# First level of the Pool reduction of the product tiles moved to accumulating DMAs, with the Pool schedule rearranged around them

A Trainium2 kernel in raw Bass, reviewed for correctness before it was run.

## The reference

~~~python
import numpy as np
import jax
import jax.numpy as jnp
def _softmax(x, axis=-1):
    return jax.nn.softmax(x, axis=axis)
def _gelu(x):
    return jax.nn.gelu(x, approximate=True)
def _silu(x):
    return jax.nn.silu(x)
def _sigmoid(x):
    return jax.nn.sigmoid(x)
def _layernorm(x, axis=-1, eps=1e-05):
    m = jnp.mean(x, axis=axis, keepdims=True)
    v = jnp.var(x, axis=axis, keepdims=True)
    return (x - m) / jnp.sqrt(v + eps)
def _scatter_add(tgt, idx, src, axis=0):
    return tgt.at[idx].add(src)
def _segment_sum(src, seg, n):
    return jax.ops.segment_sum(src, seg, n)
kernel_name = 'mk_dlrm_tower_d1_rec_r8_28813f'
def setup_inputs(seed: int=0):
    np.random.seed(seed)
    _w = jnp.asarray
    def _rec_inputs():
        import jax
        import jax.numpy as jnp
        _tk = jax.random.key(seed)
        dense_ctx = jax.random.normal(jax.random.fold_in(_tk, 190), (512, 16), jnp.float32)
        ids = jnp.stack([jax.random.randint(jax.random.fold_in(_tk, 200 + f), (512,), 0, v, jnp.int32) for f, v in enumerate([125000, 1250, 12500, 12500, 12500, 12500, 1250, 1250, 125000, 1000, 1250, 1250, 1000, 125000, 125000, 125000, 1250, 1250, 125000, 125000, 1250, 12500, 1000, 12500, 12500, 1250, 1000, 1000, 1000, 1250, 1000, 1000])], axis=1)
        tbl_0 = 0.05 * jax.random.normal(jax.random.fold_in(_tk, 500 + 0), (125000, 32), jnp.float32)
        tbl_1 = 0.05 * jax.random.normal(jax.random.fold_in(_tk, 500 + 1), (1250, 32), jnp.float32)
        tbl_2 = 0.05 * jax.random.normal(jax.random.fold_in(_tk, 500 + 2), (12500, 32), jnp.float32)
        tbl_3 = 0.05 * jax.random.normal(jax.random.fold_in(_tk, 500 + 3), (12500, 32), jnp.float32)
        tbl_4 = 0.05 * jax.random.normal(jax.random.fold_in(_tk, 500 + 4), (12500, 32), jnp.float32)
        tbl_5 = 0.05 * jax.random.normal(jax.random.fold_in(_tk, 500 + 5), (12500, 32), jnp.float32)
        tbl_6 = 0.05 * jax.random.normal(jax.random.fold_in(_tk, 500 + 6), (1250, 32), jnp.float32)
        tbl_7 = 0.05 * jax.random.normal(jax.random.fold_in(_tk, 500 + 7), (1250, 32), jnp.float32)
        tbl_8 = 0.05 * jax.random.normal(jax.random.fold_in(_tk, 500 + 8), (125000, 32), jnp.float32)
        tbl_9 = 0.05 * jax.random.normal(jax.random.fold_in(_tk, 500 + 9), (1000, 32), jnp.float32)
        tbl_10 = 0.05 * jax.random.normal(jax.random.fold_in(_tk, 500 + 10), (1250, 32), jnp.float32)
        tbl_11 = 0.05 * jax.random.normal(jax.random.fold_in(_tk, 500 + 11), (1250, 32), jnp.float32)
        tbl_12 = 0.05 * jax.random.normal(jax.random.fold_in(_tk, 500 + 12), (1000, 32), jnp.float32)
        tbl_13 = 0.05 * jax.random.normal(jax.random.fold_in(_tk, 500 + 13), (125000, 32), jnp.float32)
        tbl_14 = 0.05 * jax.random.normal(jax.random.fold_in(_tk, 500 + 14), (125000, 32), jnp.float32)
        tbl_15 = 0.05 * jax.random.normal(jax.random.fold_in(_tk, 500 + 15), (125000, 32), jnp.float32)
        tbl_16 = 0.05 * jax.random.normal(jax.random.fold_in(_tk, 500 + 16), (1250, 32), jnp.float32)
        tbl_17 = 0.05 * jax.random.normal(jax.random.fold_in(_tk, 500 + 17), (1250, 32), jnp.float32)
        tbl_18 = 0.05 * jax.random.normal(jax.random.fold_in(_tk, 500 + 18), (125000, 32), jnp.float32)
        tbl_19 = 0.05 * jax.random.normal(jax.random.fold_in(_tk, 500 + 19), (125000, 32), jnp.float32)
        tbl_20 = 0.05 * jax.random.normal(jax.random.fold_in(_tk, 500 + 20), (1250, 32), jnp.float32)
        tbl_21 = 0.05 * jax.random.normal(jax.random.fold_in(_tk, 500 + 21), (12500, 32), jnp.float32)
        tbl_22 = 0.05 * jax.random.normal(jax.random.fold_in(_tk, 500 + 22), (1000, 32), jnp.float32)
        tbl_23 = 0.05 * jax.random.normal(jax.random.fold_in(_tk, 500 + 23), (12500, 32), jnp.float32)
        tbl_24 = 0.05 * jax.random.normal(jax.random.fold_in(_tk, 500 + 24), (12500, 32), jnp.float32)
        tbl_25 = 0.05 * jax.random.normal(jax.random.fold_in(_tk, 500 + 25), (1250, 32), jnp.float32)
        tbl_26 = 0.05 * jax.random.normal(jax.random.fold_in(_tk, 500 + 26), (1000, 32), jnp.float32)
        tbl_27 = 0.05 * jax.random.normal(jax.random.fold_in(_tk, 500 + 27), (1000, 32), jnp.float32)
        tbl_28 = 0.05 * jax.random.normal(jax.random.fold_in(_tk, 500 + 28), (1000, 32), jnp.float32)
        tbl_29 = 0.05 * jax.random.normal(jax.random.fold_in(_tk, 500 + 29), (1250, 32), jnp.float32)
        tbl_30 = 0.05 * jax.random.normal(jax.random.fold_in(_tk, 500 + 30), (1000, 32), jnp.float32)
        tbl_31 = 0.05 * jax.random.normal(jax.random.fold_in(_tk, 500 + 31), (1000, 32), jnp.float32)
        _rk = jax.random.fold_in(_tk, 7)
        W_top1 = 0.0606339 * jax.random.normal(jax.random.fold_in(_tk, 801), (272, 512), jnp.float32)
        W_top2 = 0.0441942 * jax.random.normal(jax.random.fold_in(_tk, 802), (512, 256), jnp.float32)
        W_top3 = 0.0625 * jax.random.normal(jax.random.fold_in(_tk, 803), (256, 1), jnp.float32)
        b_top1 = jnp.zeros((512,), jnp.float32)
        b_top2 = jnp.zeros((256,), jnp.float32)
        return (dense_ctx, ids, tbl_0, tbl_1, tbl_2, tbl_3, tbl_4, tbl_5, tbl_6, tbl_7, tbl_8, tbl_9, tbl_10, tbl_11, tbl_12, tbl_13, tbl_14, tbl_15, tbl_16, tbl_17, tbl_18, tbl_19, tbl_20, tbl_21, tbl_22, tbl_23, tbl_24, tbl_25, tbl_26, tbl_27, tbl_28, tbl_29, tbl_30, tbl_31, W_top1, b_top1, W_top2, b_top2, W_top3)
    dense_ctx, ids, tbl_0, tbl_1, tbl_2, tbl_3, tbl_4, tbl_5, tbl_6, tbl_7, tbl_8, tbl_9, tbl_10, tbl_11, tbl_12, tbl_13, tbl_14, tbl_15, tbl_16, tbl_17, tbl_18, tbl_19, tbl_20, tbl_21, tbl_22, tbl_23, tbl_24, tbl_25, tbl_26, tbl_27, tbl_28, tbl_29, tbl_30, tbl_31, W_top1, b_top1, W_top2, b_top2, W_top3 = _rec_inputs()
    def _L0_rec_setup():
        import jax, jax.numpy as jnp
        import numpy as np
        B, F, D = (512, 32, 32)
        LAYER_SIZE = [128, 128]
        def _cin_forward(inputs, filters):
            x0 = inputs
            prev = inputs
            outs = []
            for W in filters:
                z = jnp.einsum('bhd,bmd->bhmd', x0, prev)
                b, h, m, d = z.shape
                z = z.reshape(b, h * m, d)
                cur = jnp.einsum('bpd,pn->bnd', z, W[0])
                cur = jax.nn.relu(cur)
                prev = cur
                outs.append(cur)
            result = jnp.concatenate(outs, axis=1)
            return jnp.sum(result, axis=-1)
        key = jax.random.key(seed)
        k1, k2, k3 = jax.random.split(key, 3)
        inputs = jax.random.normal(k1, (B, F, D), dtype=jnp.float32)
        field_nums = [F] + LAYER_SIZE
        filter_0 = jax.random.normal(k2, (1, field_nums[0] * field_nums[0], field_nums[1]), dtype=jnp.float32) * 0.05
        filter_1 = jax.random.normal(k3, (1, field_nums[0] * field_nums[1], field_nums[2]), dtype=jnp.float32) * 0.05
        return {'inputs': inputs, 'filter_0': filter_0, 'filter_1': filter_1}
    _L0_rec_all = _L0_rec_setup()
    _L0_rec_in = {k: v for k, v in _L0_rec_all.items() if k in ('filter_0', 'filter_1')}
    del _L0_rec_all
    return {'dense_ctx': dense_ctx, 'ids': ids, 'tbl_0': tbl_0, 'tbl_1': tbl_1, 'tbl_2': tbl_2, 'tbl_3': tbl_3, 'tbl_4': tbl_4, 'tbl_5': tbl_5, 'tbl_6': tbl_6, 'tbl_7': tbl_7, 'tbl_8': tbl_8, 'tbl_9': tbl_9, 'tbl_10': tbl_10, 'tbl_11': tbl_11, 'tbl_12': tbl_12, 'tbl_13': tbl_13, 'tbl_14': tbl_14, 'tbl_15': tbl_15, 'tbl_16': tbl_16, 'tbl_17': tbl_17, 'tbl_18': tbl_18, 'tbl_19': tbl_19, 'tbl_20': tbl_20, 'tbl_21': tbl_21, 'tbl_22': tbl_22, 'tbl_23': tbl_23, 'tbl_24': tbl_24, 'tbl_25': tbl_25, 'tbl_26': tbl_26, 'tbl_27': tbl_27, 'tbl_28': tbl_28, 'tbl_29': tbl_29, 'tbl_30': tbl_30, 'tbl_31': tbl_31, 'W_top1': W_top1, 'b_top1': b_top1, 'W_top2': W_top2, 'b_top2': b_top2, 'W_top3': W_top3, 'L0_rec_filter_0': _L0_rec_in['filter_0'], 'L0_rec_filter_1': _L0_rec_in['filter_1']}
def reference(dense_ctx, ids, tbl_0, tbl_1, tbl_2, tbl_3, tbl_4, tbl_5, tbl_6, tbl_7, tbl_8, tbl_9, tbl_10, tbl_11, tbl_12, tbl_13, tbl_14, tbl_15, tbl_16, tbl_17, tbl_18, tbl_19, tbl_20, tbl_21, tbl_22, tbl_23, tbl_24, tbl_25, tbl_26, tbl_27, tbl_28, tbl_29, tbl_30, tbl_31, W_top1, b_top1, W_top2, b_top2, W_top3, L0_rec_filter_0, L0_rec_filter_1):
    import jax
    import jax.numpy as jnp
    def _L0_rec_ref(inputs, filter_0, filter_1):
        import jax, jax.numpy as jnp
        import numpy as np
        B, F, D = (512, 32, 32)
        LAYER_SIZE = [128, 128]
        def _cin_forward(inputs, filters):
            x0 = inputs
            prev = inputs
            outs = []
            for W in filters:
                z = jnp.einsum('bhd,bmd->bhmd', x0, prev)
                b, h, m, d = z.shape
                z = z.reshape(b, h * m, d)
                cur = jnp.einsum('bpd,pn->bnd', z, W[0])
                cur = jax.nn.relu(cur)
                prev = cur
                outs.append(cur)
            result = jnp.concatenate(outs, axis=1)
            return jnp.sum(result, axis=-1)
        return _cin_forward(inputs, (filter_0, filter_1))
    e = jnp.stack([tbl_0[ids[:, 0]], tbl_1[ids[:, 1]], tbl_2[ids[:, 2]], tbl_3[ids[:, 3]], tbl_4[ids[:, 4]], tbl_5[ids[:, 5]], tbl_6[ids[:, 6]], tbl_7[ids[:, 7]], tbl_8[ids[:, 8]], tbl_9[ids[:, 9]], tbl_10[ids[:, 10]], tbl_11[ids[:, 11]], tbl_12[ids[:, 12]], tbl_13[ids[:, 13]], tbl_14[ids[:, 14]], tbl_15[ids[:, 15]], tbl_16[ids[:, 16]], tbl_17[ids[:, 17]], tbl_18[ids[:, 18]], tbl_19[ids[:, 19]], tbl_20[ids[:, 20]], tbl_21[ids[:, 21]], tbl_22[ids[:, 22]], tbl_23[ids[:, 23]], tbl_24[ids[:, 24]], tbl_25[ids[:, 25]], tbl_26[ids[:, 26]], tbl_27[ids[:, 27]], tbl_28[ids[:, 28]], tbl_29[ids[:, 29]], tbl_30[ids[:, 30]], tbl_31[ids[:, 31]]], axis=1)
    z = _L0_rec_ref(e, L0_rec_filter_0, L0_rec_filter_1)
    z = z.reshape(z.shape[0], -1)
    h = jnp.concatenate([z, dense_ctx], axis=1)
    h = jnp.maximum(h @ W_top1 + b_top1, 0.0)
    h = jnp.maximum(h @ W_top2 + b_top2, 0.0)
    y = h @ W_top3
    return y
_drawn_inputs = setup_inputs
def setup_inputs(seed=0):
    import zlib
    import numpy as np
    out = dict(_drawn_inputs(seed))
    spreads = {'b_top1': (0.0, 0.446), 'b_top2': (0.0, 0.432)}
    factors = {'tbl_0': 5.965,
     'tbl_1': 5.947,
     'tbl_2': 6.225,
     'tbl_3': 6.167,
     'tbl_4': 6.127,
     'tbl_5': 5.935,
     'tbl_6': 6.407,
     'tbl_7': 6.16,
     'tbl_8': 6.054,
     'tbl_9': 6.237,
     'tbl_10': 6.054,
     'tbl_11': 6.005,
     'tbl_12': 5.876,
     'tbl_13': 5.636,
     'tbl_14': 6.067,
     'tbl_15': 6.033,
     'tbl_16': 6.167,
     'tbl_17': 5.793,
     'tbl_18': 5.944,
     'tbl_19': 6.348,
     'tbl_20': 5.824,
     'tbl_21': 5.998,
     'tbl_22': 6.138,
     'tbl_23': 5.684,
     'tbl_24': 6.014,
     'tbl_25': 6.185,
     'tbl_26': 5.808,
     'tbl_27': 6.257,
     'tbl_28': 6.252,
     'tbl_29': 6.417,
     'tbl_30': 6.376,
     'tbl_31': 6.322,
     'L0_rec_filter_1': 8.0}
    for name, (base, spread) in spreads.items():
        noise = np.random.default_rng([zlib.crc32(name.encode()), seed]).standard_normal(out[name].shape)
        drawn = base * np.exp(spread * noise) if base else spread * noise
        out[name] = jnp.asarray(drawn.astype(out[name].dtype))
    for name, factor in factors.items():
        out[name] = (out[name] * factor).astype(out[name].dtype)
    return out
~~~

## The kernel before

This version passed the check below.

Parts that the change does not touch are left out, as marked.

~~~python
from contextlib import ExitStack
import concourse.bass as bass
from concourse import mybir
FP32 = mybir.dt.float32
FP32R = mybir.dt.float32r
INT32 = mybir.dt.int32
ALU = mybir.AluOpType
ACT = mybir.ActivationFunctionType
B, F, D = 512, 32, 32
N1 = N2 = 128
DENSE, H1, H2 = 16, 512, 256
P = 128
BLOCKS = B // P
DC = 4
COLS = DC * P
CPB = D // DC
CHUNKS = BLOCKS * CPB
HG = COLS // N2
GROUPS = F // HG
EACH = GROUPS // 2
SHIFTS = F // 2
COPIES = P // F
UNROLL = 2
CPAIRS = DC // 2
TREE = 3
LEFTS = 2
STEPS = 5
SPLIT = (1, 2)
DVE_PAIR = {0: (1,), 4: (0, 2), 8: (3,), 12: (4,)}
PAIR_ORDER = [step for steps in DVE_PAIR.values() for step in steps]
ACT_PAIR_HIGH = {5: 1, 13: 2}
ACT_HIGH16, DVE_LOW16 = 9, 16
PE_PRODUCT = {17: 1, 19: 3, 22: 0, 23: 4, 24: 2}
PRODUCT_ORDER = list(PE_PRODUCT.values())
FIRST_PAIRS = [1, 0, 2, 3, 4]
FIRST_ORDER = [1, 2, 3, 4, 0]
ACT_HIGH, DVE_LOW, DVE_SUM = 25, 28, 0
ACT_X0 = 21
ACT_X4 = 29
ACT_TURN, PE_TURN, ACT_TURNED = 1, 7, 9
ACT_LEFT, DVE_TOTAL, DVE_FOLD = 20, 24, 28
DVE_Z1_HALF, DVE_Z1, DVE_Z2, PE_Z2, ACT_Z2 = 8, 12, 16, 22, 25
LAST_TABLES = 6
WARM_UP = 16
def dlrm_tower(nc, ids, tables, w0_ab, w0_ba, w0_half, w1, w_top1, b_top1, w_top2, b_top2, w_top3, dense_t,
               identity, parity, x0_dram, out):
    ctx = ExitStack()
    with ctx:
        def sb(name, shape, dt=FP32):
            return ctx.enter_context(nc.sbuf_tensor(name, shape, dt))
        def sem(name):
            return ctx.enter_context(nc.semaphore(name))
        ident = sb("ident", [P, P])
        ids_sb = sb("ids_sb", [P, BLOCKS, F], INT32)
        ids_next = sb("ids_next", [P, F], INT32)
        rows_next = sb("rows_next", [P, F, D])
        rows = sb("rows", [P, BLOCKS, F, D])
        x0 = [sb(f"x0_{i}", [P, F, DC]) for i in range(2)]
        turn_in = sb("turn_in", [P, DC * F])
        turned = sb("turned", [P, P])
        x4 = [sb(f"x4_{i}", [P, COLS]) for i in range(2)]
        shifts = [sb(f"shifts_{i}", [P, STEPS, COLS]) for i in range(2)]
        pair = [sb(f"pair_{i}", [P, COLS]) for i in range(STEPS - 1)]
        pair_high = {step: sb(f"pair_high_{step}", [P, COLS], FP32R) for step in SPLIT}
        pair_low = {step: sb(f"pair_low_{step}", [P, COLS], FP32R) for step in SPLIT}
        pair16 = sb("pair16", [P, COLS])
        pair16_hl = sb("pair16_hl", [P, COLS], FP32R)
        w0_sb = sb("w0_sb", [P, STEPS - 1, N1])
        w0_t = sb("w0_t", [P, STEPS - 1, N1])
        w0_high = sb("w0_high", [P, len(SPLIT), N1], FP32R)
        w0_low = sb("w0_low", [P, len(SPLIT), N1], FP32R)
        w0_half_sb = sb("w0_half_sb", [P, N1])
        w0_half_r = sb("w0_half_r", [P, N1], FP32R)
        w0_half_hl = sb("w0_half_hl", [P, N1], FP32R)
        parity_sb = sb("parity_sb", [P, 2])
        w1_sb = sb("w1_sb", [P, F, N2])
        w1_high = sb("w1_high", [P, F * N2], FP32R)
        w1_low = sb("w1_low", [P, F * N2], FP32R)
        cur_high = [sb(f"cur_high_{i}", [P, COLS], FP32R) for i in range(2)]
        cur_low = [sb(f"cur_low_{i}", [P, COLS], FP32R) for i in range(2)]
        sum1 = sb("sum1", [P, BLOCKS, DC, P])
        acc = sb("acc", [P, 4, 2, N2])
        parts = [[sb(f"parts_{i}{j}", [P, EACH * HG * N2]) for j in range(2)] for i in range(2)]
        half = sb("half", [P, 1024 + 512])
        sum2 = sb("sum2", [P, BLOCKS, DC, N2])
        wt1 = sb("wt1", [P, 2, H1])
        wt1_dense = sb("wt1_dense", [DENSE, H1])
        wt2 = sb("wt2", [P, H1 // P, H2])
        wt3 = sb("wt3", [P, H2 // P])
        bt1 = sb("bt1", [P, H1 // P])
        bt2 = sb("bt2", [P, H2 // P])
        dense_sb = sb("dense_sb", [DENSE, B])
        z1 = sb("z1", [P, B])
        free = w1_sb[:].rearrange("p h n -> p (h n)")
        a1 = free[:, 0:H1 // P * B].rearrange("p (k b) -> p k b", b=B)
        a2 = free[:, H1 // P * B:(H1 + H2) // P * B].rearrange("p (k b) -> p k b", b=B)
        z1_half = free[:, (H1 + H2) // P * B:][:, 0:BLOCKS * 2 * P].rearrange("p (k h b) -> p k h b", k=BLOCKS, h=2)
        lefts = free[:, 0:LEFTS * DC * 2 * N2].rearrange("p (i t l n) -> p i t l n", i=LEFTS, t=DC, l=2)
        left = [lefts[:, i, :, :, :] for i in range(LEFTS)]
        z2, y_sb = pair[1], pair[0][0:1, 0:B]
        z2_half = free[:, H1 // P * B:(H1 + H2) // P * B].rearrange("p (k t n) -> p k t n", k=BLOCKS, t=2)
        z2_rows = rows_next[:].rearrange("p f d -> p (f d)")[:, 0:BLOCKS * N2].rearrange("p (k n) -> p k n", n=N2)
        first_x0 = parts[0][0][:, 0:DC * (F + SHIFTS)].rearrange("p (d f) -> p d f", d=DC)
        last_total = parts[0][0][:, 0:DC * N2]
        first_wide = [parts[1][i // 4][:, i % 4 * COLS:(i % 4 + 1) * COLS] for i in range(1 + STEPS)]
        def first_fields(step):
            first_field, field_step = (0, 0) if step < 0 else (SHIFTS, 0) if step == 0 else ((step - 1) * COPIES, 1)
            src = first_x0[:, 0, first_field:]
            return bass.AP(src.tensor, src.offset,
                           [[EACH * HG * N2, P], [F + SHIFTS, DC], [1, F], [field_step, COPIES]])
        def spread_out(step):
            return first_wide[1 + step].rearrange("p (d f i) -> p d f i", d=DC, f=F)
        bank = [ctx.enter_context(nc.psum_tensor(f"bank{i}", [P, COLS], FP32)) for i in range(8)]
# ... lines 114 to 132 left out
        first_gathered = [sem("first_gathered"), sem("last_gathered")]
        gathered = sem("gathered")
        ids_moved = sem("ids_moved")
        rows_ready = sem("rows_ready")
        x0_ready = sem("x0_ready")
        turn_ready = sem("turn_ready")
        transposed = sem("transposed")
        turned_ready = sem("turned_ready")
        written = sem("written")
        loaded = sem("loaded")
        x4_loaded = sem("x4_loaded")
        x4_ready = sem("x4_ready")
        paired = sem("paired")
        pair_high_done = sem("pair_high_done")
        pair_low_done = sem("pair_low_done")
        high16 = sem("high16")
        low16 = sem("low16")
        multiplied = sem("multiplied")
        cur_high_ready = sem("cur_high_ready")
        cur_low_ready = sem("cur_low_ready")
        summed = sem("summed")
        for_dve = sem("for_dve")
        for_act = sem("for_act")
        mac = sem("mac")
        act_prod = sem("act_prod")
        tree = sem("tree")
        left_copied = sem("left_copied")
        left_free = sem("left_free")
        folded = sem("folded")
        last_tree = sem("last_tree")
        z1_step = sem("z1_step")
        z2_step = sem("z2_step")
        z2_turned = sem("z2_turned")
        z2_ready = sem("z2_ready")
        top_product = sem("top_product")
        top_relu = sem("top_relu")
        y_ready = sem("y_ready")
        y_out = sem("y_out")
        block = ctx.enter_context(nc.Block())
        MACS = HG * EACH
        PAIRS = CHUNKS * CPAIRS
        WRITES, LOADS = 2, STEPS
        def wait(eng, semaphore, value):
            if not isinstance(value, int) or value > 0:
                eng.wait_ge(semaphore, value)
        def block_of(chunk):
            if isinstance(chunk, int):
                return chunk // CPB
            return (chunk >> (CPB.bit_length() - 1)).with_bounds(min_val=0, max_val=BLOCKS - 1)
        def in_block(chunk):
            if isinstance(chunk, int):
                return chunk % CPB
            return (chunk & (CPB - 1)).with_bounds(min_val=0, max_val=CPB - 1)
        def products_before(chunk, step):
            if isinstance(chunk, int) and chunk < 2:
                return (chunk - 1) * STEPS + STEPS
            return (chunk - 1) * STEPS + PRODUCT_ORDER.index(step) + 1
        def body_loop(eng, body):
            body(0, True, False)
# ... lines 192 to 195 left out
        def _(sp):
# ... lines 197 to 210 left out
            def shift_through_dram(c, u):
# ... lines 212 to 218 left out
                sp.wait_ge(written, c * (WRITES * 16))
                def load(dst, first_field, field_step, done):
                    src = bass.AP(to.tensor, to.offset + first_field * COLS,
                                  [[COLS, F], [field_step * COLS, COPIES], [1, COLS]])
                    sp.dma_start(dst, src).then_inc(done, 16)
                load(x4[u][:], 0, 0, x4_loaded)
                wait(sp, loaded, (c - 1) * (LOADS * 16))
                load(shifts[u][:, 0, :], SHIFTS, 0, loaded)
                for step in range(1, STEPS):
                    load(shifts[u][:, step, :], (step - 1) * COPIES, 1, loaded)
            shift_through_dram(1, 1)
            def body(first_chunk, first, last):
                for u in range(UNROLL):
                    if not last:
                        shift_through_dram(first_chunk + u + 2, u)
            body_loop(sp, body)
            sp.wait_ge(y_ready, 1)
            sp.dma_start(out.rearrange("b o -> o b"), y_sb).then_inc(y_out, 16)
            sp.wait_ge(y_out, 16)
        @block.gpsimd
        def _(pool):
            pool.wait_ge(ids_in, 16)
            for f in range(F):
                nc.gpsimd.indirect_dma_start(
                    out=rows[:, 0, f, :], out_offset=None, in_=tables[f],
                    in_offset=bass.IndirectOffsetOnAxis(ids_sb[:, 0, f:f + 1], 0)).then_inc(
                        first_gathered[f >= F - LAST_TABLES], 16)
            def sum_parts(chunk, pair_no, t):
                tile = pair_no * 2 + t % 2
                src, width, at = parts[t // 2 % 2][t % 2], EACH * HG * N2 // 2, 0
                if t % 2 == 0:
                    pool.wait_ge(act_prod, (pair_no + 1) * (2 * EACH))
                    pool.wait_ge(mac, (pair_no + 1) * (2 * MACS))
                for level in range(TREE):
                    if level > 0:
                        pool.wait_ge(tree, tile * TREE + level)
                    if level == TREE - 1:
                        dst = left[t // DC % LEFTS][:, t % DC, :, :].rearrange("p l n -> p (l n)")
                        if t % DC == 0:
                            pool.wait_ge(left_free, chunk + 1)
                    else:
                        dst = half[:, at:at + width]
                    nc.gpsimd.tensor_tensor(dst, src[:, 0:width], src[:, width:2 * width],
                                            ALU.add).then_inc(tree, 1)
                    src, at, width = dst, at + width, width // 2
            def pair_lows(c, which):
                for i in which:
                    step = SPLIT[i]
                    pool.wait_ge(pair_high_done, (c - 1) * len(SPLIT) + i + 1)
                    pool.wait_ge(multiplied, products_before(c, step))
                    nc.gpsimd.tensor_tensor(pair_low[step][:], pair[step - 1][:], pair_high[step][:].bitcast(FP32),
                                            ALU.subtract).then_inc(pair_low_done, 1)
            tiles = CPB * DC
            rows_at = tiles - 2 * DC - 7
            EARLY = F * (tiles - 1 - rows_at) // tiles
            late = {t: [] for t in range(tiles)}
            for f in range(EARLY, F):
                late[(f - EARLY) * (rows_at - 1) // (F - EARLY)].append(f)
            for f in range(EARLY):
                late[rows_at + 1 + f * (tiles - 1 - rows_at) // EARLY].append(f)
            def gather(f):
                nc.gpsimd.indirect_dma_start(
                    out=rows_next[:, f, :], out_offset=None, in_=tables[f],
                    in_offset=bass.IndirectOffsetOnAxis(ids_next[:, f:f + 1], 0)).then_inc(gathered, 16)
            def fetch_ids(k):
                nc.gpsimd.tensor_copy(ids_next[:], ids_sb[:, bass.ds(k, 1), :].rearrange(
                    "p o f -> p (o f)")).then_inc(ids_moved, 1)
                pool.wait_ge(ids_moved, k)
            def block_body(k, next_block, one_after):
                for t in range(tiles if next_block else tiles - 1):
                    if t % DC == DC - 1 and (next_block or t < tiles - DC - 1):
                        pair_lows(k * CPB + t // DC + 2, (0,))
                    if t % DC == 0 and (next_block or t < tiles - DC):
                        pair_lows(k * CPB + t // DC + 1, range(1, len(SPLIT)))
                    sum_parts(k * CPB + t // DC, k * (tiles // 2) + t // 2, t)
                    if next_block and t == rows_at:
                        pool.wait_ge(gathered, (k + 1) * (F * 16))
                        nc.gpsimd.tensor_copy(
                            rows[:, bass.ds(k + 1, 1), :, :].rearrange("p o f d -> p (o f d)"),
                            rows_next[:].rearrange("p f d -> p (f d)")).then_inc(rows_ready, 1)
                        if one_after:
                            fetch_ids(k + 2)
                            pool.wait_ge(rows_ready, k + 2)
                    if (next_block and t < rows_at) or (one_after and t > rows_at):
                        for f in late[t]:
                            gather(f)
            pool.wait_ge(first_gathered[0], (F - LAST_TABLES) * 16)
            pool.wait_ge(first_gathered[1], LAST_TABLES * 16)
            nc.gpsimd.memset(half[:, 0:1], 0.0).then_inc(rows_ready, 1)
            fetch_ids(1)
            for f in range(EARLY):
                gather(f)
            pair_lows(1, (0,))
            with pool.Fori(0, BLOCKS - 2) as k:
                block_body(k, True, True)
            block_body(BLOCKS - 2, True, False)
            block_body(BLOCKS - 1, False, False)
        def rows_of(c):
            return rows[:, bass.ds(block_of(c), 1), :, bass.ds(in_block(c) * DC, DC)].rearrange("p o f d -> p (o f) d")
        def act_x0_waits(act, c):
            wait(act, act_prod, (c - 1) * (2 * EACH * CPAIRS))
            wait(act, mac, (c - 1) * (2 * MACS * CPAIRS))
        def act_x0(act, c, u):
            nc.scalar.copy(x0[u][:], rows_of(c)).then_inc(x0_ready, 1)
        def act_turn_waits(act, c):
            act.wait_ge(rows_ready, block_of(c) + 1)
            wait(act, transposed, c - 1)
        def act_turn(act, c):
            nc.scalar.copy(turn_in[:].rearrange("p (f d) -> p f d", d=DC), rows_of(c)).then_inc(turn_ready, 1)
        def act_turned(act, c):
# ... lines 329 to 336 left out
        def act_left(act, c, u, pairs_before):
            act.wait_ge(tree, (c + 1) * (DC * TREE))
            act.wait_ge(paired, pairs_before)
            nc.scalar.copy(x4_bank[:].rearrange("p (t n) -> p t n", t=DC),
                           left[u][:, :, 0, :]).then_inc(left_copied, 1)
        def act_pair_high(act, c, step):
            act.wait_ge(paired, c * STEPS + PAIR_ORDER.index(step) + 1)
# ... lines 344 to 349 left out
        def act_high(act, c, u):
            act.wait_ge(multiplied, (c + 1) * STEPS)
            wait(act, for_dve, (c - 1) * (2 * EACH * CPAIRS))
            nc.scalar.activation(cur_high[u][:], cur_bank[:], ACT.Relu).then_inc(cur_high_ready, 1)
        def act_spread(step):
            nc.scalar.copy(spread_out(step), first_fields(step)).then_inc(act_wide, 1)
        @block.scalar
        def _(act):
            act.wait_ge(w0_in, 5 * 16)
            nc.scalar.copy(w0_half_r[:], w0_half_sb[:]).then_inc(w0_half_high, 1)
            act.wait_ge(w0_done, 1)
            nc.scalar.copy(w0_high[:], w0_sb[:, SPLIT[0] - 1:SPLIT[-1], :]).then_inc(w0_high_done, 1)
            act.wait_ge(w1_in, 16)
            nc.scalar.copy(w1_high[:], w1_sb[:].rearrange("m h n -> m (h n)")).then_inc(w1_high_done, 1)
# ... lines 364 to 376 left out
            def body(first_chunk, first, last):
                for u in range(UNROLL):
                    c = first_chunk + u
                    for q in range(CPAIRS):
                        pair_no = c * CPAIRS + q
                        if q == 0:
                            act.wait_ge(x0_ready, c + 1)
                        for e in range(EACH):
                            for ab in range(2):
                                slot = q * 2 * GROUPS + 4 * e + ab
                                if slot == ACT_X0 and not (last and u == UNROLL - 1):
                                    act_x0_waits(act, c + 1)
                                if slot == ACT_TURN and not last:
                                    act_turn_waits(act, c + 2)
                                if e == 0:
                                    wait(act, tree, (pair_no - 2) * (2 * TREE) + ab * TREE + 1)
                                act.wait_ge(for_act, (pair_no * EACH + e) * 2 + ab + 1)
                                for i in range(HG):
                                    h, at = 2 * e * HG + i, (e * HG + i) * N2
                                    ins = nc.scalar.activation(
                                        parts[q][ab][:, at:at + N2], act_bank[ab][:, i * N2:(i + 1) * N2],
                                        ACT.Copy, scale=x0[u][:, h, 2 * q + ab:2 * q + ab + 1])
                                ins.then_inc(act_prod, 1)
                                if slot == ACT_X0 and not (last and u == UNROLL - 1):
                                    act_x0(act, c + 1, 1 - u)
                                if slot in ACT_PAIR_HIGH and not (last and u == UNROLL - 1):
                                    act_pair_high(act, c + 1, ACT_PAIR_HIGH[slot])
                                if slot == ACT_HIGH16 and not (last and u == UNROLL - 1):
                                    act_high16(act, c + 1)
                                if slot == ACT_HIGH and not (last and u == UNROLL - 1):
# ... lines 407 to 433 left out
        def dve_pair(dve, c, u, step):
# ... lines 435 to 447 left out
            else:
                wait(dve, multiplied, products_before(c, step))
                if step in SPLIT:
                    wait(dve, pair_low_done, (c - 2) * len(SPLIT) + SPLIT.index(step) + 1)
                dst = pair[step - 1]
            nc.vector.tensor_tensor(dst[:], fields, shifted, ALU.mult).then_inc(paired, 1)
        def dve_low16(dve, c):
            dve.wait_ge(high16, c + 1)
            nc.vector.tensor_tensor(pair16_hl[P // 2:, :], pair16[P // 2:, :], pair16_hl[P // 2:, :].bitcast(FP32),
                                    ALU.subtract).then_inc(low16, 1)
        def dve_low(dve, c, u):
            dve.wait_ge(cur_high_ready, c + 1)
            wait(dve, for_dve, (c - 1) * (2 * EACH * CPAIRS))
            nc.vector.scalar_tensor_tensor(
                out=cur_low[u][:], in0=cur_bank[:], scalar=0.0, in1=cur_high[u][:].bitcast(FP32),
                op0=ALU.max, op1=ALU.subtract).then_inc(cur_low_ready, 1)
        def dve_sum(dve, c):
            s1 = sum1[:, bass.ds(block_of(c), 1), :, :].rearrange("p o d b -> p (o d b)")
            wait(dve, summed, c)
            nc.vector.scalar_tensor_tensor(
                out=s1, in0=cur_bank[:], scalar=0.0, in1=s1, op0=ALU.max, op1=ALU.add).then_inc(summed, 1)
        def dve_z2(dve, first_block, end_block):
            dve.wait_ge(folded, end_block * CPB)
            n = slice(first_block, end_block)
            nc.vector.tensor_tensor(z2_half[:, n, :, :], sum2[:, n, 0:2, :], sum2[:, n, 2:4, :],
                                    ALU.add).then_inc(z2_step, 1)
            dve.wait_ge(z2_step, 1 if first_block == 0 else 3)
            nc.vector.tensor_tensor(z2_rows[:, n, :], z2_half[:, n, 0, :], z2_half[:, n, 1, :],
                                    ALU.add).then_inc(z2_step, 1)
        def dve_total(dve, c, u):
            dve.wait_ge(left_copied, c + 1)
            half_total = x4_bank[:].rearrange("p (t n) -> p t n", t=DC)
            nc.vector.tensor_tensor(half_total, half_total, left[u][:, :, 1, :], ALU.add).then_inc(left_free, 1)
        def dve_fold(dve, c, k, total):
            dve.wait_ge(left_free, c + LEFTS + 1)
            s2 = sum2[:, bass.ds(k, 1), :, :].rearrange("p o t n -> p (o t n)")
            nc.vector.scalar_tensor_tensor(
                out=s2, in0=total, scalar=0.0, in1=s2, op0=ALU.max, op1=ALU.add).then_inc(folded, 1)
        @block.vector
        def _(dve):
            nc.vector.memset(sum1[:], 0.0).then_inc(zeroed, 1)
            nc.vector.memset(sum2[:], 0.0).then_inc(zeroed, 1)
            nc.vector.memset(acc[:, 0, 0, 0:1], 0.0).then_inc(left_free, LEFTS)
            dve.wait_ge(w0_in, 5 * 16)
            nc.vector.tensor_tensor(w0_sb[:], w0_sb[:], w0_t[:], ALU.add).then_inc(w0_done, 1)
            dve.wait_ge(w0_half_high, 1)
            dve.wait_ge(w0_done, 1)
# ... lines 495 to 497 left out
            nc.vector.scalar_tensor_tensor(
                out=w0_half_hl[:], in0=w0_half_r[:].bitcast(FP32), scalar=parity_sb[:, 1:2], in1=w0_t[:, 0, :],
                op0=ALU.mult, op1=ALU.add).then_inc(w0_done, 1)
            dve.wait_ge(w0_high_done, 1)
            nc.vector.tensor_tensor(w0_low[:], w0_sb[:, SPLIT[0] - 1:SPLIT[-1], :], w0_high[:].bitcast(FP32),
                                    ALU.subtract).then_inc(w0_done, 1)
            dve.wait_ge(w1_high_done, 1)
            nc.vector.tensor_tensor(w1_low[:], w1_sb[:].rearrange("m h n -> m (h n)"), w1_high[:].bitcast(FP32),
                                    ALU.subtract).then_inc(w1_low_done, 1)
            dve.wait_ge(zeroed, 2)
            def first_copy(to, first_field, end_field):
                nc.vector.tensor_copy(
                    first_x0[:, :, to:to + end_field - first_field],
                    rows[:, 0, first_field:end_field, 0:DC].rearrange("p f d -> p d f")).then_inc(first_fields_ready, 1)
            dve.wait_ge(first_gathered[0], (F - LAST_TABLES) * 16)
            first_copy(0, 0, F - LAST_TABLES)
# ... lines 514 to 523 left out
            def body(first_chunk, first, last):
                for u in range(UNROLL):
                    c = first_chunk + u
                    for q in range(CPAIRS):
                        pair_no = c * CPAIRS + q
                        for e in range(EACH):
                            slot = q * 2 * GROUPS + 4 * e
                            if slot == DVE_SUM:
                                dve_sum(dve, c)
                            if slot == DVE_TOTAL and not (first and u == 0):
                                dve_total(dve, c - 1, 1 - u)
                            if not (last and u == UNROLL - 1):
                                for step in DVE_PAIR.get(slot, ()):
                                    dve_pair(dve, c + 1, 1 - u, step)
# ... lines 538 to 541 left out
                            elif slot == DVE_Z1_HALF:
                                dve.wait_ge(summed, CHUNKS)
                                nc.vector.tensor_tensor(z1_half, sum1[:, :, 0:2, :], sum1[:, :, 2:4, :],
                                                        ALU.add).then_inc(z1_step, 1)
                            elif slot == DVE_Z1:
                                dve.wait_ge(z1_step, 1)
                                nc.vector.tensor_tensor(z1[:].rearrange("p (k b) -> p k b", k=BLOCKS),
                                                        z1_half[:, :, 0, :], z1_half[:, :, 1, :],
                                                        ALU.add).then_inc(z1_step, 1)
                            elif slot == DVE_Z2:
                                dve_z2(dve, 0, BLOCKS - 1)
                            if slot == DVE_FOLD and not (first and u == 0):
                                dve_fold(dve, c - 1, block_of(c - 1), x4_bank[:])
                            dve.wait_ge(for_dve, (pair_no * EACH + e + 1) * 2)
                            for n in range(e * HG, (e + 1) * HG):
                                for ab in range(2):
                                    i, h = n % HG, (2 * e + 1) * HG + n % HG
                                    before = dst = acc[:, u * CPAIRS + q, ab, :]
                                    if n == 0:
                                        before = parts[q][ab][:, 0:N2]
                                        dve.wait_ge(act_prod, pair_no * (2 * EACH) + ab + 1)
                                    else:
                                        dve.wait_ge(mac, pair_no * (2 * MACS) + 2 * n + ab - 1)
                                    if n == MACS - 1:
                                        dst = parts[q][ab][:, 0:N2]
                                    nc.vector.scalar_tensor_tensor(
                                        out=dst, in0=dve_bank[e % 2 * 2 + ab][:, i * N2:(i + 1) * N2],
                                        scalar=x0[u][:, h, 2 * q + ab:2 * q + ab + 1], in1=before, op0=ALU.mult,
                                        op1=ALU.add).then_inc(mac, 1)
            body_loop(dve, body)
            dve.wait_ge(act_prod, PAIRS * (2 * EACH))
            src, width = parts[CPAIRS - 1][1], EACH * HG * N2 // 2
            for level in range(TREE):
                if level == 0:
                    dve.wait_ge(mac, PAIRS * (2 * MACS))
                else:
                    dve.wait_ge(last_tree, level)
                dst = src[:, 0:width]
                if level == TREE - 1:
                    dst = left[(CHUNKS - 1) % LEFTS][:, DC - 1, :, :].rearrange("p l n -> p (l n)")
                nc.vector.tensor_tensor(dst, src[:, 0:width], src[:, width:2 * width], ALU.add).then_inc(last_tree, 1)
                width //= 2
            dve.wait_ge(last_tree, TREE)
            dve.wait_ge(tree, CHUNKS * (DC * TREE) - TREE)
            last_left = left[(CHUNKS - 1) % LEFTS]
            nc.vector.tensor_tensor(last_total.rearrange("p (t n) -> p t n", t=DC), last_left[:, :, 0, :],
                                    last_left[:, :, 1, :], ALU.add).then_inc(left_free, 1)
            dve_fold(dve, CHUNKS - 1, BLOCKS - 1, last_total)
            dve_z2(dve, BLOCKS - 1, BLOCKS)
        def pe_turn(pe, c):
            pe.wait_ge(turn_ready, c)
            wait(pe, summed, c - 1)
            nc.tensor.transpose(turn_bank[:, 0:P], turn_in[:], ident[:]).then_inc(transposed, 1)
        def pe_product(pe, c, step, order=PRODUCT_ORDER, turn=True):
            if step == order[0]:
                wait(pe, summed, c)
                if turn:
                    pe.wait_ge(turned_ready, c + 1)
            if step == 0:
                pe.wait_ge(low16, c + 1)
                terms = [(w0_half_hl[:], pair16_hl[:])]
            elif step in SPLIT and not (isinstance(c, int) and c == 0):
                i = SPLIT.index(step)
                pe.wait_ge(pair_low_done, (c - 1) * len(SPLIT) + i + 1)
                terms = [(w0_high[:, i, :], pair_high[step][:]), (w0_low[:, i, :], pair_high[step][:]),
                         (w0_high[:, i, :], pair_low[step][:])]
            else:
                pe.wait_ge(paired, c * STEPS + PAIR_ORDER.index(step) + 1)
                terms = [(w0_sb[:, step - 1, :], pair[step - 1][:])]
            for i, (filters, products) in enumerate(terms):
                ins = nc.tensor.matmul(cur_bank[:], filters, products, start=step == order[0] and i == 0,
                                       stop=step == order[-1] and i == len(terms) - 1)
            ins.then_inc(multiplied, 1)
        def pe_z2(pe, first_block, end_block):
            pe.wait_ge(z2_step, 2 if first_block == 0 else 4)
            for k in range(first_block, end_block):
                ins = nc.tensor.transpose(turn_bank[:, k * P:(k + 1) * P], z2_rows[:, k, :], ident[:])
# ... lines 619 to 623 left out
        def _(pe):
# ... lines 625 to 629 left out
            for i, step in enumerate([-1] + PAIR_ORDER):
                if step < 2:
                    pe.wait_ge(dve_wide, 1 + i)
                else:
                    pe.wait_ge(act_wide, step - 1)
                for d in range(DC):
# ... lines 636 to 642 left out
            def body(first_chunk, first, last):
                for u in range(UNROLL):
                    c = first_chunk + u
                    for q in range(CPAIRS):
                        pair_no = c * CPAIRS + q
                        for e in range(EACH):
                            for ab, kind in ((0, 0), (0, 1), (1, 0), (1, 1)):
                                g = 2 * e + kind
                                if kind == 0:
                                    dst, ready = act_bank[ab], for_act
                                    wait(pe, act_prod, (pair_no * EACH + e - 1) * 2 + ab + 1)
                                else:
                                    dst, ready = dve_bank[e % 2 * 2 + ab], for_dve
                                    wait(pe, mac, (pair_no * EACH + e - 1) * (2 * HG))
                                t = 2 * q + ab
                                cols, fields = slice(t * P, (t + 1) * P), slice(g * COLS, (g + 1) * COLS)
                                slot = q * 2 * GROUPS + 4 * e + 2 * ab + kind
                                if slot == 0:
                                    pe.wait_ge(cur_high_ready, c + 1)
                                def product(cur_half, w1_half, **flags):
                                    return nc.tensor.matmul(dst[:], cur_half[u][:, cols], w1_half[:, fields], **flags)
                                product(cur_high, w1_high, start=True, stop=False)
                                if slot == 1:
# ... lines 666 to 669 left out
                                if slot > 0:
                                    product(cur_low, w1_high, start=False, stop=True).then_inc(ready, 1)
                                if slot in PE_PRODUCT and not (last and u == UNROLL - 1):
                                    pe_product(pe, c + 1, PE_PRODUCT[slot], turn=not last)
                                if slot == PE_TURN and not last:
                                    pe_turn(pe, c + 2)
                                if slot == PE_Z2 and last and u == UNROLL - 1:
                                    pe_z2(pe, 0, BLOCKS - 1)
            body_loop(pe, body)
            pe.wait_ge(top_in, 7 * 16)
            pe.wait_ge(z1_step, 2)
            pe.wait_ge(act_prod, PAIRS * (2 * EACH))
            for i in range(H1 // P):
                n = slice(i * P, (i + 1) * P)
                if a1_bank[i] is x4_bank:
                    pe.wait_ge(folded, CHUNKS - 1)
                if i == H1 // P - 1:
                    pe.wait_ge(mac, PAIRS * (2 * MACS) - 2 * HG)
                nc.tensor.matmul(a1_bank[i][:], wt1[:, 0, n], z1[:], start=True, stop=False)
                nc.tensor.matmul(a1_bank[i][:], wt1_dense[:, n], dense_sb[:], start=False, stop=False)
# ... lines 690 to 708 left out
def kernel(**inputs):
# ... lines 710 to 741 left out
    ap = {n: nc.dram_tensor(n, a.shape, mybir.dt.from_np(a.dtype), kind="ExternalInput").ap()
          for n, a in arrays.items()}
    out = nc.dram_tensor("y_dram", (B, 1), FP32, kind="ExternalOutput").ap()
    x0_dram = nc.dram_tensor("x0_scratch", (2, F + SHIFTS, COLS), FP32, kind="Internal").ap()
# ... lines 746 to 752 left out
~~~

## The change

Each `parts` tile of 2048 columns is reduced to 256 columns of `left`. The first and widest of the three adds leaves GpSimd compute: a DMA with `accum_op=ALU.add` folds the upper 1024 columns onto the lower 1024 in place. GpSimd keeps two narrow adds per tile, so `TREE` becomes 2 and `half` shrinks to 512 columns. Both DMAs of a pair are started first, and gathers and `pair_lows` fill the time until they land.

~~~diff
--- before.py
+++ after.py
@@ -21,9 +21,10 @@
 SHIFTS = F // 2
 COPIES = P // F
 UNROLL = 2
 CPAIRS = DC // 2
-TREE = 3
+TREE = 2
+LAST_TREE = 3
 LEFTS = 2
 STEPS = 5
 SPLIT = (1, 2)
 DVE_PAIR = {0: (1,), 4: (0, 2), 8: (3,), 12: (4,)}
@@ -80,9 +81,9 @@
         cur_low = [sb(f"cur_low_{i}", [P, COLS], FP32R) for i in range(2)]
         sum1 = sb("sum1", [P, BLOCKS, DC, P])
         acc = sb("acc", [P, 4, 2, N2])
         parts = [[sb(f"parts_{i}{j}", [P, EACH * HG * N2]) for j in range(2)] for i in range(2)]
-        half = sb("half", [P, 1024 + 512])
+        half = sb("half", [P, 512])
         sum2 = sb("sum2", [P, BLOCKS, DC, N2])
         wt1 = sb("wt1", [P, 2, H1])
         wt1_dense = sb("wt1_dense", [DENSE, H1])
         wt2 = sb("wt2", [P, H1 // P, H2])
@@ -154,8 +155,9 @@
         for_dve = sem("for_dve")
         for_act = sem("for_act")
         mac = sem("mac")
         act_prod = sem("act_prod")
+        added = sem("added")
         tree = sem("tree")
         left_copied = sem("left_copied")
         left_free = sem("left_free")
         folded = sem("folded")
@@ -242,26 +244,26 @@
                 nc.gpsimd.indirect_dma_start(
                     out=rows[:, 0, f, :], out_offset=None, in_=tables[f],
                     in_offset=bass.IndirectOffsetOnAxis(ids_sb[:, 0, f:f + 1], 0)).then_inc(
                         first_gathered[f >= F - LAST_TABLES], 16)
+            def add_halves(pair_no, q, whole):
+                pool.wait_ge(act_prod, (pair_no + 1) * (2 * EACH))
+                pool.wait_ge(mac, (pair_no + 1) * (2 * MACS))
+                nc.gpsimd.tensor_tensor(half[:, 0:1], half[:, 0:1], half[:, 0:1], ALU.subtract)
+                width = EACH * HG * N2 // 2
+                for ab in range(2 if whole else 1):
+                    nc.gpsimd.dma_start(parts[q][ab][:, 0:width], parts[q][ab][:, width:2 * width],
+                                        accum_op=ALU.add).then_inc(added, 16)
             def sum_parts(chunk, pair_no, t):
                 tile = pair_no * 2 + t % 2
-                src, width, at = parts[t // 2 % 2][t % 2], EACH * HG * N2 // 2, 0
-                if t % 2 == 0:
-                    pool.wait_ge(act_prod, (pair_no + 1) * (2 * EACH))
-                    pool.wait_ge(mac, (pair_no + 1) * (2 * MACS))
-                for level in range(TREE):
-                    if level > 0:
-                        pool.wait_ge(tree, tile * TREE + level)
-                    if level == TREE - 1:
-                        dst = left[t // DC % LEFTS][:, t % DC, :, :].rearrange("p l n -> p (l n)")
-                        if t % DC == 0:
-                            pool.wait_ge(left_free, chunk + 1)
-                    else:
-                        dst = half[:, at:at + width]
-                    nc.gpsimd.tensor_tensor(dst, src[:, 0:width], src[:, width:2 * width],
-                                            ALU.add).then_inc(tree, 1)
-                    src, at, width = dst, at + width, width // 2
+                pool.wait_ge(added, (tile + 1) * 16)
+                src = parts[t // 2 % 2][t % 2]
+                nc.gpsimd.tensor_tensor(half[:], src[:, 0:512], src[:, 512:1024], ALU.add).then_inc(tree, 1)
+                if t % DC == 0:
+                    pool.wait_ge(left_free, chunk + 1)
+                pool.wait_ge(tree, tile * TREE + 1)
+                nc.gpsimd.tensor_tensor(left[t // DC % LEFTS][:, t % DC, :, :].rearrange("p l n -> p (l n)"),
+                                        half[:, 0:256], half[:, 256:512], ALU.add).then_inc(tree, 1)
             def pair_lows(c, which):
                 for i in which:
                     step = SPLIT[i]
                     pool.wait_ge(pair_high_done, (c - 1) * len(SPLIT) + i + 1)
@@ -284,25 +286,29 @@
                 nc.gpsimd.tensor_copy(ids_next[:], ids_sb[:, bass.ds(k, 1), :].rearrange(
                     "p o f -> p (o f)")).then_inc(ids_moved, 1)
                 pool.wait_ge(ids_moved, k)
             def block_body(k, next_block, one_after):
-                for t in range(tiles if next_block else tiles - 1):
-                    if t % DC == DC - 1 and (next_block or t < tiles - DC - 1):
-                        pair_lows(k * CPB + t // DC + 2, (0,))
-                    if t % DC == 0 and (next_block or t < tiles - DC):
-                        pair_lows(k * CPB + t // DC + 1, range(1, len(SPLIT)))
-                    sum_parts(k * CPB + t // DC, k * (tiles // 2) + t // 2, t)
-                    if next_block and t == rows_at:
-                        pool.wait_ge(gathered, (k + 1) * (F * 16))
-                        nc.gpsimd.tensor_copy(
-                            rows[:, bass.ds(k + 1, 1), :, :].rearrange("p o f d -> p (o f d)"),
-                            rows_next[:].rearrange("p f d -> p (f d)")).then_inc(rows_ready, 1)
-                        if one_after:
-                            fetch_ids(k + 2)
-                            pool.wait_ge(rows_ready, k + 2)
-                    if (next_block and t < rows_at) or (one_after and t > rows_at):
-                        for f in late[t]:
-                            gather(f)
+                for t in range(0, tiles, 2):
+                    whole = next_block or t < tiles - 2
+                    add_halves(k * (tiles // 2) + t // 2, t // 2 % 2, whole)
+                    for s in (t, t + 1):
+                        if (next_block and s < rows_at) or (one_after and s > rows_at):
+                            for f in late[s]:
+                                gather(f)
+                        if s % DC == DC - 1 and (next_block or s < tiles - DC - 1):
+                            pair_lows(k * CPB + s // DC + 2, (0,))
+                        if s % DC == 0 and (next_block or s < tiles - DC):
+                            pair_lows(k * CPB + s // DC + 1, range(1, len(SPLIT)))
+                    for s in (t, t + 1) if whole else (t,):
+                        sum_parts(k * CPB + t // DC, k * (tiles // 2) + t // 2, s)
+                        if next_block and s == rows_at:
+                            pool.wait_ge(gathered, (k + 1) * (F * 16))
+                            nc.gpsimd.tensor_copy(
+                                rows[:, bass.ds(k + 1, 1), :, :].rearrange("p o f d -> p (o f d)"),
+                                rows_next[:].rearrange("p f d -> p (f d)")).then_inc(rows_ready, 1)
+                            if one_after:
+                                fetch_ids(k + 2)
+                                pool.wait_ge(rows_ready, k + 2)
             pool.wait_ge(first_gathered[0], (F - LAST_TABLES) * 16)
             pool.wait_ge(first_gathered[1], LAST_TABLES * 16)
             nc.gpsimd.memset(half[:, 0:1], 0.0).then_inc(rows_ready, 1)
             fetch_ids(1)
@@ -570,19 +576,19 @@
                                         op1=ALU.add).then_inc(mac, 1)
             body_loop(dve, body)
             dve.wait_ge(act_prod, PAIRS * (2 * EACH))
             src, width = parts[CPAIRS - 1][1], EACH * HG * N2 // 2
-            for level in range(TREE):
+            for level in range(LAST_TREE):
                 if level == 0:
                     dve.wait_ge(mac, PAIRS * (2 * MACS))
                 else:
                     dve.wait_ge(last_tree, level)
                 dst = src[:, 0:width]
-                if level == TREE - 1:
+                if level == LAST_TREE - 1:
                     dst = left[(CHUNKS - 1) % LEFTS][:, DC - 1, :, :].rearrange("p l n -> p (l n)")
                 nc.vector.tensor_tensor(dst, src[:, 0:width], src[:, width:2 * width], ALU.add).then_inc(last_tree, 1)
                 width //= 2
-            dve.wait_ge(last_tree, TREE)
+            dve.wait_ge(last_tree, LAST_TREE)
             dve.wait_ge(tree, CHUNKS * (DC * TREE) - TREE)
             last_left = left[(CHUNKS - 1) % LEFTS]
             nc.vector.tensor_tensor(last_total.rearrange("p (t n) -> p t n", t=DC), last_left[:, :, 0, :],
                                     last_left[:, :, 1, :], ALU.add).then_inc(left_free, 1)
~~~

## The check

The check is the build for the chip, then a run in the instruction-level simulator with its race detector on. The run must end, and the outputs must be finite and agree with the reference within bounds. The ways it can end:

A. it passes
B. a data race: two accesses to the same memory (SBUF, PSUM or DRAM) that nothing orders, a PSUM bank conflict among them
C. a semaphore race: a wait that different increments can meet, or an increment or clear that is not ordered with a wait and can change what the wait sees
D. deadlock or hang: instructions wait on each other for ever, whether the build finds the cycle, the simulator stops, or the run times out
E. NaN or inf turns up in an output or on the way
F. wrong values: finite, but they differ from the reference by more than the check allows
G. a read of memory that was never written or still holds another tile's data, or an access out of bounds
H. the build refuses the kernel: no space, an operand or instruction that the hardware rules do not allow, or a check of the builder such as low-precision accumulation
I. the chip stops the program with an error

## The review, before the run

**Least trusted: the semaphore `added`.** For every whole pair, `add_halves` starts two DMAs back to back, one per `ab`, and both do `.then_inc(added, 16)`. Pool then runs `pool.wait_ge(added, (tile + 1) * 16)` for the even tile while the odd tile's DMA is also in flight.
- For pair 0 the first wait asks for 16 and up to 32 can arrive. The odd DMA alone, or a mix of partial increments from both, can meet it.
- The next instruction reads `src[:, 0:1024]` of `parts[0][0]`, which the even DMA may still be rewriting. Its `tree` increment then lets ACT overwrite that tile.
- The Trainium skill (DMA: Bandwidth & Descriptors) says completion is not FIFO per issuing engine. It asks for one semaphore per in-flight slot.
- The second wait, for 32, is sound because it covers everything issued. Only the even wait of each whole pair is ambiguous, and that recurs in 63 of 64 pairs.

The rest of the kernel avoids this pattern.
- `first_gathered` is two semaphores, because 26 gathers are waited for while 6 more are in flight.
- `wait(sp, loaded, (c - 1) * (LOADS * 16))` stands between the `x4` load and the shift loads, where its visible effect is to keep two chunks' increments apart.
- `gathered` is awaited only at its full total.

**Second doubt: `half` within Pool.**
- Previously each reuse of a `half` region followed a Pool wait on `tree` that covered the last reader.
- Now tile t's second add reads `half[:, 0:512]`, and tile t+1's first add overwrites it after a wait on `added` only.
- The dummy `half[:, 0:1]` subtract has no increment and is followed by a write of the same column.
- These are same-engine WAR and WAW hazards. Each Q7 core handles its own partitions in order, so the values should survive. A detector that demands a semaphore here would report them, but later than the first `added` wait.

**Counts.**
- DMAs number 63·2 + 1 = 127, and the last wait is 127·16, so nothing is left short.
- `tree` ends at 127·2 = 254, which equals `CHUNKS * (DC * TREE) - TREE`.
- ACT's reuse wait, `(pair_no - 2) * (2 * TREE) + ab * TREE + 1`, still names the first add of the right tile. `act_left` wants 8 per chunk, which is right.
- DVE keeps three levels for the last tile through `LAST_TREE`. No DMA touches that tile, because `whole` is false there.

**Deadlock.**
- `pair_lows(c+1, (1,))` now follows the wait for pair 2c. It needs ACT slot 13, and PE needs its result at slot 24. Pair 2c finishes in slots 0–15, so there is no cycle.
- `pair_lows(c+2, (0,))` moved ahead of the sum of tile t=2. It needs ACT slot 5 of chunk c+1, which waits for tiles of pair 2c, and those are already summed.
- `pair_low_done` keeps its order of increments.

**Gathers.** With `rows_at` = 17 and `EARLY` = 14, the late gathers fall at s = 0..15 and the early ones at 18..31. The copy and `fetch_ids` at s = 17 still separate them, so `rows_next` and `ids_next` are safe.

**DMA operands.** Source columns 1024:2048 and destination 0:1024 are disjoint, fp32 and 128 partitions. The DMA is issued from GpSimd, which accumulation requires. The waits on `act_prod` and `mac` precede it, so all 2048 columns are written.

**Initialisation.** `half[:, 0:1]` is set by the memset before the dummy reads it, and later values are finite.

**Numerics.** The pairing of the adds is unchanged: 1024 apart, then 512, then 256.

**`left`.** The `left_free` wait still precedes the write at `t % DC == 0`.

Chances: A 0.18, B 0.24, C 0.50, D 0.02, E 0.01, F 0.02, G 0.01, H 0.02, I 0.00.

Forecast: C.

## The result

The version failed with a semaphore race.

~~~text
SemaphoreRace: Pool (I-350) waits for semaphore $141 added >= 16, which can be met by Pool (I-319) (incremented it to 16) and also by Pool (I-320) (incremented it to 32): on hardware the wait may pass after either.
~~~

## The repair

A later version passed the same check. Against the failing version:

~~~diff
--- before.py
+++ after.py
@@ -76,19 +76,20 @@
         parity_sb = sb("parity_sb", [P, 2])
         w1_sb = sb("w1_sb", [P, F, N2])
         w1_high = sb("w1_high", [P, F * N2], FP32R)
         w1_low = sb("w1_low", [P, F * N2], FP32R)
         cur_high = [sb(f"cur_high_{i}", [P, COLS], FP32R) for i in range(2)]
         cur_low = [sb(f"cur_low_{i}", [P, COLS], FP32R) for i in range(2)]
         sum1 = sb("sum1", [P, BLOCKS, DC, P])
         acc = sb("acc", [P, 4, 2, N2])
         parts = [[sb(f"parts_{i}{j}", [P, EACH * HG * N2]) for j in range(2)] for i in range(2)]
-        half = sb("half", [P, 512])
+        half = [sb(f"half_{i}", [P, 512]) for i in range(2)]
+        mark = sb("mark", [P, 1])
         sum2 = sb("sum2", [P, BLOCKS, DC, N2])
         wt1 = sb("wt1", [P, 2, H1])
         wt1_dense = sb("wt1_dense", [DENSE, H1])
         wt2 = sb("wt2", [P, H1 // P, H2])
         wt3 = sb("wt3", [P, H2 // P])
         bt1 = sb("bt1", [P, H1 // P])
         bt2 = sb("bt2", [P, H2 // P])
         dense_sb = sb("dense_sb", [DENSE, B])
         z1 = sb("z1", [P, B])
@@ -150,19 +151,19 @@
         low16 = sem("low16")
         multiplied = sem("multiplied")
         cur_high_ready = sem("cur_high_ready")
         cur_low_ready = sem("cur_low_ready")
         summed = sem("summed")
         for_dve = sem("for_dve")
         for_act = sem("for_act")
         mac = sem("mac")
         act_prod = sem("act_prod")
-        added = sem("added")
+        added = [sem("added_a"), sem("added_b")]
         tree = sem("tree")
         left_copied = sem("left_copied")
         left_free = sem("left_free")
         folded = sem("folded")
         last_tree = sem("last_tree")
         z1_step = sem("z1_step")
         z2_step = sem("z2_step")
         z2_turned = sem("z2_turned")
         z2_ready = sem("z2_ready")
@@ -242,33 +243,33 @@
             pool.wait_ge(ids_in, 16)
             for f in range(F):
                 nc.gpsimd.indirect_dma_start(
                     out=rows[:, 0, f, :], out_offset=None, in_=tables[f],
                     in_offset=bass.IndirectOffsetOnAxis(ids_sb[:, 0, f:f + 1], 0)).then_inc(
                         first_gathered[f >= F - LAST_TABLES], 16)
             def add_halves(pair_no, q, whole):
                 pool.wait_ge(act_prod, (pair_no + 1) * (2 * EACH))
                 pool.wait_ge(mac, (pair_no + 1) * (2 * MACS))
-                nc.gpsimd.tensor_tensor(half[:, 0:1], half[:, 0:1], half[:, 0:1], ALU.subtract)
+                nc.gpsimd.tensor_tensor(mark[:], mark[:], mark[:], ALU.subtract)
                 width = EACH * HG * N2 // 2
                 for ab in range(2 if whole else 1):
                     nc.gpsimd.dma_start(parts[q][ab][:, 0:width], parts[q][ab][:, width:2 * width],
-                                        accum_op=ALU.add).then_inc(added, 16)
+                                        accum_op=ALU.add).then_inc(added[ab], 16)
             def sum_parts(chunk, pair_no, t):
                 tile = pair_no * 2 + t % 2
-                pool.wait_ge(added, (tile + 1) * 16)
+                pool.wait_ge(added[t % 2], (pair_no + 1) * 16)
                 src = parts[t // 2 % 2][t % 2]
-                nc.gpsimd.tensor_tensor(half[:], src[:, 0:512], src[:, 512:1024], ALU.add).then_inc(tree, 1)
+                nc.gpsimd.tensor_tensor(half[t % 2][:], src[:, 0:512], src[:, 512:1024], ALU.add).then_inc(tree, 1)
                 if t % DC == 0:
                     pool.wait_ge(left_free, chunk + 1)
                 pool.wait_ge(tree, tile * TREE + 1)
                 nc.gpsimd.tensor_tensor(left[t // DC % LEFTS][:, t % DC, :, :].rearrange("p l n -> p (l n)"),
-                                        half[:, 0:256], half[:, 256:512], ALU.add).then_inc(tree, 1)
+                                        half[t % 2][:, 0:256], half[t % 2][:, 256:512], ALU.add).then_inc(tree, 1)
             def pair_lows(c, which):
                 for i in which:
                     step = SPLIT[i]
                     pool.wait_ge(pair_high_done, (c - 1) * len(SPLIT) + i + 1)
                     pool.wait_ge(multiplied, products_before(c, step))
                     nc.gpsimd.tensor_tensor(pair_low[step][:], pair[step - 1][:], pair_high[step][:].bitcast(FP32),
                                             ALU.subtract).then_inc(pair_low_done, 1)
             tiles = CPB * DC
             rows_at = tiles - 2 * DC - 7
@@ -304,19 +305,20 @@
                             pool.wait_ge(gathered, (k + 1) * (F * 16))
                             nc.gpsimd.tensor_copy(
                                 rows[:, bass.ds(k + 1, 1), :, :].rearrange("p o f d -> p (o f d)"),
                                 rows_next[:].rearrange("p f d -> p (f d)")).then_inc(rows_ready, 1)
                             if one_after:
                                 fetch_ids(k + 2)
                                 pool.wait_ge(rows_ready, k + 2)
             pool.wait_ge(first_gathered[0], (F - LAST_TABLES) * 16)
             pool.wait_ge(first_gathered[1], LAST_TABLES * 16)
-            nc.gpsimd.memset(half[:, 0:1], 0.0).then_inc(rows_ready, 1)
+            nc.gpsimd.memset(mark[:], 0.0).then_inc(rows_ready, 1)
+            pool.wait_ge(rows_ready, 1)
             fetch_ids(1)
             for f in range(EARLY):
                 gather(f)
             pair_lows(1, (0,))
             with pool.Fori(0, BLOCKS - 2) as k:
                 block_body(k, True, True)
             block_body(BLOCKS - 2, True, False)
             block_body(BLOCKS - 1, False, False)
         def rows_of(c):
~~~

## Which parts matter

Each of these was run through the same check:

- only the part of the repair at lines 265 to 265 (from `half[:, 0:256], half[:, 256:512], ALU.add).then_inc(tree, 1)`) of the failing version: was refused by the build ("IndexError: too many indices for AP: access pattern is 1-dimensional, but 2 were indexed /   line 240, in dlrm_tower: @block.gpsimd /   line 319, in _: block_body(k, True, True)")

## Why

**The fault.** `add_halves` starts both DMAs of a whole pair in one short loop, `for ab in range(2 if whole else 1):`. Each ends in `.then_inc(added, 16)`, and nothing waits between them. `sum_parts` later waits for the even tile alone with `pool.wait_ge(added, (tile + 1) * 16)`.

**The arithmetic of the message.** At pair 0, `added` starts at 0. The DMA for `ab = 0` raises it by 16 and the DMA for `ab = 1` raises it by 16 again. The wait for tile 0 is `(0 + 1) * 16 = 16`.

That matches the tool: a wait for `added >= 16`, with one DMA that took the count to 16 and a second that took it to 32. The values 16 and 32 are the first two increments of the semaphore, which places the report at pair 0, on the first trip of the loop.

The order 16 then 32 is only the simulator's order. If each has finished in part, the count can reach 16 while the even DMA is still adding into `parts[0][0]`. The wait then lets `src[:, 0:512], src[:, 512:1024]` be read too early. The first add's `tree` increment in turn tells ACT that it may overwrite the tile.

The same holds in every whole pair, since the even wait of pair p asks for `(2p + 1) * 16` while both of its DMAs may be in flight. The odd wait, `(2p + 2) * 16`, covers everything issued so far and is not ambiguous.

**What removes it.** Three lines of the repair act together:
- `added = [sem("added_a"), sem("added_b")]`
- `.then_inc(added[ab], 16)`
- `pool.wait_ge(added[t % 2], (pair_no + 1) * 16)`

Each semaphore now has at most one producer per pair. Pool waits for both tiles of a whole pair in `sum_parts` before it reaches the next `add_halves`. So at most one DMA is in flight on each semaphore, and a wait for `(pair_no + 1) * 16` needs the full increment of that very DMA.

The counts close. There are 64 pairs, so `added_a` ends at 64 · 16. The last pair is not whole, so `added_b` ends at 63 · 16, and no wait asks `added_b` for that pair's odd tile. This is a cure and does not merely silence the check.

**What has nothing to do with this message.**
- Splitting `half` in two orders its reuse. Before tile t+2 rewrites `half[t % 2]`, tile t+1 has waited for `tree >= (t + 1) * TREE + 1`, a count that includes tile t's second add.
- Moving the dummy subtract to `mark` takes it off the `half` columns.
- `pool.wait_ge(rows_ready, 1)` makes Pool itself wait for the memset. The failing version already ordered the memset before the first dummy subtract through ACT: in chunk 0, slot 1, ACT passes `act.wait_ge(rows_ready, block_of(c) + 1)` with the value 1, and the first subtract follows a Pool wait for all eight `act_prod` increments of pair 0.

None of these touches `added`.

**What the evidence does not settle.** The one partial run applied only the second add's new `half[t % 2]` operands to a `half` that was still a single tensor. The build refused it with an IndexError, so it says nothing about either hazard.

Whether the three `added` lines alone would pass is not run. It is therefore open whether the check would next have objected to the single `half` or to the dummy subtract on it.

## On a chip

Yes, it could do harm: the Trainium skill (DMA: Bandwidth & Descriptors) reports on trn2 that when two DMAs in flight share a semaphore, the later one's engine completions can fill the count, and freshly landed data was read stale. Here some partitions of an even tile could be summed before the upper half was added in, or ACT could overwrite columns the DMA still uses, which would give wrong sums with no error. This kernel was not run on a chip, and the gathers and `pair_lows` between issue and wait may make the harm rare.

## The review in hindsight

The forecast was right in letter and in place. The deciding step was to put numbers on one pair: "For pair 0 the first wait asks for 16 and up to 32 can arrive." It looked at what could be in flight at the moment of the wait, where the totals alone (127 DMAs, last wait 127·16) balance and show nothing. Comparing with `first_gathered`, which the kernel already splits in two, supported the point.

The review also said the odd wait is sound, which the arithmetic confirms. Its argument that the rearranged `pair_lows` cause no deadlock agrees with the repaired version, which keeps that schedule and passes.

One smaller step was stated without its reason: "`half[:, 0:1]` is set by the memset before the dummy reads it". It holds: ACT waits for `rows_ready` to reach 1 at slot 1 of chunk 0, and the first subtract waits for all eight `act_prod` increments of pair 0. The repair's `pool.wait_ge(rows_ready, 1)` states the same order on Pool itself. No run shows whether the reuse of `half`, raised as the second doubt, would have been reported.

## What to carry to other kernels

When work moves from an engine's own instructions to DMAs, list for each wait every DMA that may be in flight on its semaphore at that moment. If nothing waits between their issues and the wait's value is below what all of them together can bring, it does not name the DMA it is meant for, even when the totals balance. Give each in-flight DMA its own semaphore, or wait only for the full total, or have the issuing engine wait for the earlier ones in full before it issues the next. Check also that whatever was issued earlier on a semaphore is waited for in full before the next round is issued on it.
